# A change to a kernel

A Trainium2 kernel in raw Bass. Each change is traced through the code before it is run; then its result is given, and at the end why.

## The inputs

From the reference program:

~~~python
kernel_name = 'mk_vit_tower_cls_d2_tok_img768_r4_c0331a'
~~~

The reference program's inputs, by name, type and shape:

~~~text
x: float32 [4, 3, 64, 64]
cls_tok: float32 [1, 1, 192]
L0_tok_W0: float32 [64, 48]
L0_tok_b0: float32 [64]
L0_tok_W1: float32 [64, 192]
L0_tok_b1: float32 [64]
L0_tok_W2: float32 [64, 768]
L0_tok_b2: float32 [64]
L0_tok_Wf: float32 [192, 192]
L0_tok_bf: float32 [192]
L0_tok_idx0: int32 [4096]
L0_tok_idx1: int32 [1024]
L0_tok_idx2: int32 [256]
L0_attn_sc_token: float32 [1, 196, 192]
L0_attn_W_qkv: float32 [192, 576]
L0_attn_W_proj: float32 [192, 192]
L0_attn_b_proj: float32 [192]
L0_ffn_phi: float32 [192, 32, 32]
L0_ffn_scale: float32 [1]
L0_ffn_w1: float32 [32, 192, 768]
L0_ffn_b1: float32 [32, 768]
L0_ffn_w2: float32 [32, 768, 192]
L0_ffn_b2: float32 [32, 192]
L1_attn_w_in: float32 [576, 192]
L1_attn_b_in: float32 [576]
L1_attn_w_sf: float32 [576, 3]
L1_attn_b_sf: float32 [576]
L1_attn_h: float32 [48, 512]
L1_attn_norm_w: float32 [192]
L1_attn_w_out: float32 [192, 192]
L1_attn_b_out: float32 [192]
L1_ffn_router_w: float32 [192, 8]
L1_ffn_wi: float32 [8, 192, 768]
L1_ffn_wo: float32 [8, 768, 192]
~~~

## The kernel

This version passes the check below. Parts that the changes do not touch are left out, as marked.

~~~python
from contextlib import ExitStack
import concourse.bass as bass
from concourse import mybir
STAGES = 5
P = 128
B = 4
D = 192
DC = 2
DK = D // DC
NP_ = 256
JT = NP_ // P
TAIL = B * JT
NT = TAIL + 1
L = NP_ + 1
QUAD = 32
LN_EPS = 1e-5
# ... lines 17 to 23 left out
def bc(ap, axis, n):
    v = ap.unsqueeze(axis)
    return v.broadcast_to([*v.shape[:axis], n, *v.shape[axis + 1:]])
class Core:
    def __init__(self, nc, ctx):
        self.nc, self.ctx = nc, ctx
        self.in_stage, self.stage_sems = False, []
        self.ps = ctx.enter_context(nc.psum_tensor("banks", [P, 8, 512], F32))
        self.ident = self.sb("ident", [P, P])
        self.h = self.sb("h", [P, NT, D])
        self.xn = self.sb("xn", [P, NT, D])
        self.xt = self.sb("xt", [DK, DC, NT * P])
        self.stats = self.sb("stats", [P, NT, 6])
        self.mv = self.sb("mv", [P, NT, 2])
        self.veps = self.sb("veps", [P, NT])
        self.half = self.sb("half", [P, NT])
        self.rs = self.sb("rs", [P, NT])
        self.ones = self.sb("ones", [P, P])
        self.s_half, self.s_ones = self.sem("half_ready"), self.sem("ones_ready")
        self.preload = []
        self.s_ident = self.sem("ident_loaded")
    def sb(self, name, shape, dt=F32, ctx=None):
        return (ctx or self.ctx).enter_context(self.nc.sbuf_tensor(name, shape, dt))
    def sem(self, name):
        s = self.nc.alloc_semaphore(name=name)
        if self.in_stage:
            self.stage_sems.append(s)
        return s
class Norm:
    def __init__(self, k, tag):
        self.k = k
        self.stats = k.sem(f"{tag}_norm_stats")
        self.moments = k.sem(f"{tag}_norm_moments")
        self.veps = k.sem(f"{tag}_norm_veps")
        self.rstd = k.sem(f"{tag}_norm_rstd")
        self.normed = k.sem(f"{tag}_norm_normed")
        self.turned = k.sem(f"{tag}_norm_turned")
        self.xt_ready = k.sem(f"{tag}_norm_xt_ready")
    def vector(self, dve):
        k = self.k
        for t in range(NT):
            dve.bn_stats(k.stats[:, t, :], k.h[:, t, :]).then_inc(self.stats, 1)
        for t in range(NT):
            dve.wait_ge(self.stats, t + 1)
            dve.bn_aggr(k.mv[:, t, :], k.stats[:, t, :]).then_inc(self.moments, 1)
        dve.wait_ge(self.moments, NT)
        dve.tensor_scalar(k.veps[:, :], k.mv[:, :, 1], LN_EPS, None, ALU.add).then_inc(self.veps, 1)
        dve.wait_ge(self.rstd, 1)
        for t in range(NT):
            dve.tensor_scalar(k.xn[:, t, :], k.h[:, t, :], k.mv[:, t, 0:1], k.rs[:, t:t + 1],
                              ALU.subtract, ALU.mult).then_inc(self.normed, 1)
    def gpsimd(self, pool):
        k = self.k
        pool.wait_ge(self.veps, 1)
        pool.tensor_tensor(k.rs[:, :], k.veps[:, :], k.half[:, :], ALU.pow).then_inc(self.rstd, 1)
    def tensor(self, pe, src_ready=None):
        k = self.k
        src_ready = src_ready or self.normed
        for t in range(NT):
            pe.wait_ge(src_ready, t + 1)
            for c in range(DC):
                at = (t % 2) * 2 * P + c * P
                mm = pe.transpose(k.ps[0:DK, t // 2, at:at + P], k.xn[:, t, c * DK:(c + 1) * DK],
                                  k.ident[:, :])
            mm.then_inc(self.turned, 1)
    def scalar(self, act):
        k = self.k
        for g in range((NT + 1) // 2):
            n = min(2, NT - 2 * g)
            act.wait_ge(self.turned, 2 * g + n)
            act.activation(
                k.xt[:, :, 2 * g * P:(2 * g + n) * P].rearrange("p c (t q) -> p t c q", t=n),
                k.ps[0:DK, g, 0:2 * n * P].rearrange("p (t c q) -> p t c q", t=n, c=DC),
                ACT.Copy).then_inc(self.xt_ready, 1)
NORM_BANKS = (NT + 1) // 2
# ... lines 99 to 102 left out
def stage_tok(k, a):
    nc, ps = k.nc, k.ps
    with ExitStack() as st:
        def sb(name, shape, dt=F32):
            return k.sb(name, shape, dt, st)
# ... lines 108 to 124 left out
        x2t = sb("x2t", [48, 2, B, P])
        y0t = sb("y0t", [E_TOK, B * NP_])
        y1t = sb("y1t", [E_TOK, B * 64])
# ... lines 128 to 133 stand in the diff
        cls_in = k.sem("tok_cls_loaded")
        got = [k.sem(f"tok_gathered{i}") for i in range(3)]
        got0 = [got[0], k.sem("tok_gathered0b")]
# ... lines 137 to 144 left out
        with nc.Block() as block:
            @block.sync
            def _(sp):
                sp.dma_start(idx2[:, :], a["idx2"]).then_inc(idx_in, 16)
# ... lines 149 to 154 stand in the diff
                sp.dma_start(tb[:, :], a["tb"]).then_inc(w_in, 16)
                sp.dma_start(wf[:, :, :], a["twf"]).then_inc(w_in, 16)
                sp.dma_start(up1[:, :], a["up1"]).then_inc(w_in, 16)
# ... lines 158 to 161 left out
                for b in range(B):
                    sp.dma_start(k.h[QUAD * b:QUAD * b + 1, TAIL, :], a["cls"]).then_inc(cls_in, 16)
                for dst, src, loaded in k.preload:
                    sp.dma_start(dst, src).then_inc(loaded, 16)
                sp.wait_ge(cls_in, 16 * B)
            @block.gpsimd
            def _(pool):
                pool.memset(k.h[:, TAIL, :], 0.0).then_inc(cls_zero, 1)
                pool.memset(k.half[:, :], -0.5).then_inc(k.s_half, 1)
                pool.memset(k.ones[:, :], 1.0).then_inc(k.s_ones, 1)
                pool.wait_ge(idx_in, 48)
                for j in range(2):
                    pool.indirect_dma_start(g2[:, j, :], None, a["x2"],
                                            bass.IndirectOffsetOnAxis(ap=idx2[:, j:j + 1], axis=0)
                                            ).then_inc(got[2], 16)
                for j in range(8):
# ... lines 178 to 183 stand in the diff
                                            ).then_inc(got0[j // G_TOK], 16)
# ... lines 185 to 190 stand in the diff
                        mm = pe.transpose(ps[0:48, j, b * P:(b + 1) * P],
                                          g2[:, j, b * 48:(b + 1) * 48], k.ident[:, :])
                    mm.then_inc(tr2, 1)
                pe.wait_ge(w_in, 16 * (7 + B))
                pe.wait_ge(xt2, 2)
                for g in range(G_TOK):
                    mm = pe.matmul(ps[0:E_TOK, 2, 0:64].rearrange("p (b t) -> p b t", b=B),
# ... lines 198 to 209 stand in the diff
                mm.then_inc(tr1, 1)
                pe.wait_ge(xt1, 1)
                for c in range(2):
                    mm = pe.matmul(ps[0:E_TOK, 2, 256:512].rearrange("p (b t) -> p b t", b=B),
# ... lines 214 to 219 stand in the diff
                mm.then_inc(zm1, 1)
                for i in range(2):
                    pe.wait_ge(by0, i + 1)
                    for b in range(B):
                        mm = pe.transpose(ps[0:48, i, b * P:(b + 1) * P],
                                          g0b[:, i, b, :], k.ident[:, :])
# ... lines 226 to 232 left out
                for t in range(TAIL):
                    b, j = t // JT, t % JT
                    out = ps[:, (3, 4, 6, 7)[b], j * D:(j + 1) * D]
                    pe.wait_ge(yr0[b // 2], 1)
                    pe.matmul(out, y0t[:, t * P:(t + 1) * P], wf[:, 0, :], start=True, stop=False)
                    pe.matmul(out, up1[:, j * P:(j + 1) * P], z1[:, b, :], start=False, stop=False)
                    pe.matmul(out, up2[:, j * P:(j + 1) * P], z2[:, b, :], start=False,
# ... lines 240 to 249 stand in the diff
                                   ps[0:16, 3 + i, 0:2 * D], ACT.Copy).then_inc(zr2, 1)
                act.wait_ge(zm1, 1)
                for i in range(2):
                    act.activation(z1[0:64, 2 * i:2 * i + 2, :].rearrange("p b d -> p (b d)"),
                                   ps[0:64, 6 + i, 0:2 * D], ACT.Copy).then_inc(zr1, 1)
                act.wait_ge(ym0, 2)
                act.activation(y0t[:, 512:1024], ps[0:E_TOK, 5, :], ACT.Identity,
                               bias=tb[:, 0:1]).then_inc(yr0[1], 1)
            @block.vector
            def _(dve):
                dve.wait_ge(ym2, 1)
                dve.tensor_scalar(y2t[:, :], ps[0:E_TOK, 2, 0:64], tb[:, 2:3], None,
                                  ALU.add).then_inc(yr2, 1)
# ... lines 263 to 269 left out
                dve.tensor_scalar(y1t[:, :], ps[0:E_TOK, 2, 256:512], tb[:, 1:2], None,
                                  ALU.add).then_inc(yr1, 1)
# ... lines 272 to 282 left out
                dve.tensor_scalar(y0t[:, 0:512], ps[0:E_TOK, 2, :], tb[:, 0:1], None,
                                  ALU.add).then_inc(yr0[0], 1)
                for b in range(B):
# ... lines 286 to 291 stand in the diff
        @block.sync
        def _(sp):
            for b in range(B):
                sp.dma_start(out[b, 1:L, :].rearrange("(j p) d -> p j d", p=P),
                             k.h[:, JT * b:JT * (b + 1), :]).then_inc(stored, 16)
                sp.dma_start(out[b, 0:1, :], k.h[QUAD * b:QUAD * b + 1, TAIL, :]).then_inc(stored, 16)
            sp.wait_ge(stored, 16 * 2 * B)
HEADS = 12
DH = D // HEADS
# ... lines 301 to 304 left out
VW = QUAD
K_TILES = ((0, P), (P, P), (2 * P, 99), (2 * P + 98, 99))
# ... lines 307 to 309 left out
def alloc_attn(k, a, st):
# ... lines 311 to 314 left out
    k.head_mask = k.sb("head_mask", [P, HC, QUAD], F32, st)
# ... lines 316 to 320 left out
    k.preload += [(dst, a[n], k.s_attn_w) for dst, n in (
# ... lines 322 to 326 left out
def stage_attn(k, a):
    nc, ps = k.nc, k.ps
    with ExitStack() as st:
        def sb(name, shape, dt=F32):
            return k.sb(name, shape, dt, st)
# ... lines 332 to 349 left out
        norm = Norm(k, "attn")
# ... lines 351 to 358 left out
        scored_t, exped, cls_in, pv = (k.sem(f"attn_{n}") for n in ("scores_t", "exp", "cls_columns", "pv"))
# ... lines 360 to 364 left out
        with nc.Block() as block:
            @block.gpsimd
            def _(pool):
# ... lines 368 to 377 left out
                for n in range(CHUNKS):
                    b, c = n // HC, n % HC
                    for i in range(4):
# ... lines 381 to 386 left out
                        at = QUAD * b + 4 * c + g
# ... lines 388 to 396 left out
            def _(pe):
# ... lines 398 to 447 left out
                def scores(n, i):
# ... lines 449 to 451 left out
                    for q in range(2):
                        g = i % 2 * 2 + q
                        row = slice(QUAD * g, QUAD * g + DH)
# ... lines 455 to 467 left out
                def scores_t(n, i):
# ... lines 469 to 473 left out
                    for u in range(2):
                        at, kr = K_TILES[i % 2 * 2 + u]
# ... lines 476 to 506 left out
                def spread(n):
                    pe.wait_ge(rwide_r, n + 1)
                    for j in range(JT):
                        mm = pe.matmul(ps[:, 7, NP_ + j * P:NP_ + (j + 1) * P], rwide[:, n % 2, j, :],
                                       k.ident[:, :], start=True, stop=True)
                    mm.then_inc(rinv_b, 1)
# ... lines 513 to 528 left out
                for t in range(4):
                    at, kr = K_TILES[t]
# ... lines 531 to 560 left out
            def _(act):
                act.wait_ge(k.s_attn_w, 16 * N_ATTN_W)
                act.wait_ge(v3_m, 1)
                for c in range(HC):
                    act.wait_ge(ksc_m, c + 1)
                    act.activation(kt[:, c, :, L:NK], bc(ps[:, 5 + c, 0:SC], 1, B), ACT.Identity,
                                   bias=k.one_row[:, 0:1]).then_inc(ksc_r, 1)
# ... lines 568 to 580 left out
                for b in range(B):
                    for c in range(HC):
                        act.wait_ge(q_m, b * HC + c + 1)
                        act.activation(qt[:, c, b, :], ps[:, c, 0:L], ACT.Copy,
                                       scale=DH ** -0.5).then_inc(q_r, 1)
# ... lines 586 to 597 left out
                for n in range(CHUNKS):
                    for i in range(4):
# ... lines 600 to 603 left out
                        at = 2 + s % 2 * 2
# ... lines 605 to 613 left out
            def _(dve):
# ... lines 615 to 630 left out
                def negmax(n, i):
# ... lines 632 to 635 left out
                    at = QUAD * 2 * p + DH
# ... lines 637 to 647 left out
                for n in range(CHUNKS + 1):
                    for i in range(4):
# ... lines 650 to 656 left out
                        if i == 2 and n >= 1:
                            m = n - 1
                            dve.wait_ge(rinv_b, m + 1)
                            dve.tensor_tensor(ot[:, m // HC % 2, m % HC, :], oc[:, m % 2, 0:NP_],
                                              ps[:, 7, NP_:2 * NP_], ALU.mult).then_inc(ot_r, 1)
                        if i == 3 and n >= 1 and n % HC == 0:
# ... lines 663 to 665 left out
                            dve.tensor_tensor(hh, hh, ps[:, 7, 0:JT * D].rearrange("p (j d) -> p j d", j=JT),
                                              ALU.add).then_inc(h_r, 1)
# ... lines 668 to 672 left out
                dve.tensor_tensor(otc[:, :, 0:P:QUAD], clso[:, :, :].rearrange("p b c -> p c b"),
                                  rcls[:, :].rearrange("p (b c) -> p c b", b=B), ALU.mult).then_inc(otc_r, 1)
                dve.wait_ge(proj_c, 1)
                dve.tensor_tensor(k.h[:, TAIL, :], k.h[:, TAIL, :], ps[:, 5, 0:D],
                                  ALU.add).then_inc(h_r, 1)
def layout_attn(i):
# ... lines 679 to 681 left out
    def quarters(w):
        o = np.zeros((D, HEADS, QUAD), w.dtype)
        o[:, :, :DH] = w.reshape(D, HEADS, DH)
        return rows(o.reshape(D, HC * P))
    w = i["L0_attn_W_qkv"]
    wp = np.zeros((HC, HG4, QUAD, D), np.float32)
    wp[:, :, :DH] = i["L0_attn_W_proj"].reshape(HC, HG4, DH, D)
    wp[0, 0, DH] = i["L0_attn_b_proj"]
    mask = np.zeros((P, HC, QUAD), np.float32)
    for h in range(HEADS):
        mask[QUAD * (h % 4):QUAD * (h % 4) + DH, h // 4, h] = 1
    row = np.arange(P)
    sums = (row[:, None] == row[None, :] // QUAD * QUAD + DH).astype(np.float32)
    return {
        "wq": quarters(w[:, 0:D]), "wk": quarters(w[:, D:2 * D]), "wv": rows(w[:, 2 * D:]),
# ... lines 697 to 699 left out
        "one_row": (row % QUAD == DH).astype(np.float32).reshape(P, 1),
    }
EX = 32
SL = 32
ES = EX * SL
HID = 768
HJ = HID // P
R = P // SL
# ... lines 708 to 724 stand in the diff
        slots = k.sb("slots", [DK, DC, EX, B * SL], F32, st)
        cwt = k.sb("combine_t", [P, EC, NT * P], F32, st)
        cst = k.sb("expert_share_t", [EX, NT * P], F32, st)
        soft_dispatch(k, a, slots, cwt, cst)
        soft_experts(k, a, slots, cwt, cst)
# ... lines 730 to 747 stand in the diff
        se = sb("se", [P, NT, EX])
        fs = sb("fs", [P, NT, EX])
# ... lines 750 to 882 stand in the diff
                    act.activation(cst[:, c * 512:c * 512 + w], ps[0:EX, c, 0:w],
# ... lines 884 to 926 stand in the diff
                    dve.scalar_tensor_tensor(fs[:, t, :], f0[:, t, :], 1.0, se[:, t, :], ALU.mult,
                                             ALU.mult, accum_out=z[:, t:t + 1]).then_inc(fs_r, 1)
# ... lines 929 to 945 stand in the diff
        hid = k.sb("hid", [P, 2, HJ, P], F32, st)
        eo = k.sb("eo", [P, B, EC, D], F32, st)
        l1, gelu, l2, eo_r, used, comb, comb_c, added = (
            k.sem(f"soft_{n}") for n in ("layer1", "gelu", "layer2", "eo_ready", "weights_used",
                                         "combined", "combined_cls", "h_added"))
        FREE = R * B
        with nc.Block() as block:
            @block.sync
            def _(sp):
                with sp.Fori(1, EC) as i:
# ... lines 956 to 960 left out
            def _(pe):
                def layer1(i, r):
                    pe.wait_ge(k.s_w[r], i * 32 + 32)
                    for j in range(HJ):
                        for d in range(DC):
                            rhs = slots[:, d, ds(i * R + r, 1), :].rearrange("p e n -> p (e n)")
# ... lines 967 to 988 left out
                pe.wait_ge(eo_r, FREE + EX * B)
                for t in range(TAIL):
                    out = ps[:, t // 2, (t % 2) * D:(t % 2 + 1) * D]
                    col = slice(t * P, (t + 1) * P)
                    for e in range(EC):
                        pe.matmul(out, cwt[:, e, col], eo[:, t // JT, e, :], start=e == 0, stop=False)
                    pe.matmul(out, cst[:, col], k.b2[:, :], start=False, stop=True).then_inc(comb, 1)
                for b in range(B):
                    at = TAIL * P + QUAD * b
# ... lines 998 to 1002 left out
            def _(act):
                with act.Fori(0, EC) as i:
                    for r in range(R):
                        for j in range(HJ):
                            if j % 3 == 0:
                                act.wait_ge(l1, (i * R + r) * 2 + j // 3 + 1)
                            ins = act.activation(
                                hid[:, r % 2, j, :],
                                ps[:, 2 * (r % 2) + j // 3, (j % 3) * P:(j % 3 + 1) * P], ACT.Gelu,
                                bias=k.b1[:, ds(i * R + r, 1), j])
# ... lines 1013 to 1015 left out
            def _(dve):
# ... lines 1017 to 1043 left out
CH = 4
UC = 6
HG = 8
NG = NH // HG
# ... lines 1048 to 1051 left out
GP_ = HG // 2
HROWS = 2 * NG
RMS_EPS = 1e-6
class Mixer:
    def __init__(self, k, st):
        def sb(name, shape):
            return k.sb(f"hy_{name}", shape, F32, st)
        self.x0d = k.nc.dram_tensor("x0_rows", (2, DK, B, L), F32, kind="Internal").ap()
        self.x1, self.v = (sb(n, [P, JT, NH * B * CH]) for n in ("x1", "v"))
        self.x1c, self.vc = (sb(n, [P, CH * B]) for n in ("x1_cls", "v_cls"))
        self.band = sb("band", [P, 2, HG, BANDW])
        self.xrep = sb("x0_spread", [P, 2, GP_, L])
        self.hrow = sb("row", [P, L])
        self.own = sb("own_pair", [P, NG, 2])
        self.sel = sb("sel", [P, GP_, P])
        self.band_in = [k.sem(f"hy_band_loaded{r}") for r in range(2)]
        self.xrep_in = [k.sem(f"hy_x0_loaded{r}") for r in range(2)]
        self.const_in = k.sem("hy_mix_consts_loaded")
    def load_band(self, sp, a, g):
        sp.dma_start(self.band[:, g % 2, :, :], a["hband"][g]).then_inc(self.band_in[g % 2], 16)
    def load_x0(self, sp, g):
        for u in range(GP_):
            row = 2 * CH * (g * GP_ + u)
# ... lines 1075 to 1082 left out
def hyena_inputs(k, a, x):
    nc, ps = k.nc, k.ps
    with ExitStack() as st:
        def sb(name, shape, dt=F32):
            return k.sb(name, shape, dt, st)
# ... lines 1088 to 1095 left out
        norm = Norm(k, "hy")
# ... lines 1097 to 1100 left out
        with nc.Block() as block:
            @block.sync
            def _(sp):
# ... lines 1104 to 1119 left out
            def _(pool):
# ... lines 1121 to 1123 left out
            def _(pe):
# ... lines 1125 to 1141 left out
                def turn(q):
                    pe.wait_ge(c2, q + 1)
                    if q >= 3:
                        pe.wait_ge(xr, 2 * (q - 2))
                    for j in range(JT):
                        for b in range(B):
                            mm = pe.transpose(ps[:, 6 + j, b * DK:(b + 1) * DK],
                                              uc[:, q - 2, b, 1 + j * P:1 + (j + 1) * P],
                                              k.ident[0:DK, 0:DK])
                    mm.then_inc(tm, 1)
# ... lines 1152 to 1225 left out
    nc, ps = k.nc, k.ps
# ... lines 1227 to 1231 left out
        def sb(name, shape, dt=F32):
            return k.sb(name, shape, dt, st)
# ... lines 1234 to 1326 left out
                def squares(c):
                    pe.wait_ge(ysq_r, c + 1)
                    if c == 0:
                        pe.matmul(ps[:, MS, 0:NT], k.ident[:, :], zero[:, :], start=True, stop=False)
                    for t in range(JT):
                        pe.matmul(ps[:, MS, t * B:(t + 1) * B], ysq[:, c, 1 + t * P:1 + (t + 1) * P], image[:, :],
                                  start=False, stop=False)
                    pe.matmul(ps[:, MS, TAIL:NT], tail[:, :], ysq[:, c, 0:1], start=False,
                              stop=c == NG - 1).then_inc(ms_m, 1)
# ... lines 1336 to 1441 left out
    row = np.arange(P)
    spread = (lambda w: np.tile(w.reshape(NG, QUAD, -1).transpose(1, 0, 2), (B, 1, 1)))
# ... lines 1444 to 1470 left out
    nc, ps = k.nc, k.ps
    with ExitStack() as st:
        def sb(name, shape, dt=F32):
            return k.sb(name, shape, dt, st)
        rw = sb("router_w", [DK, DC, SE])
        tri = sb("before", [P, P])
# ... lines 1477 to 1508 left out
        norm = Norm(k, "switch")
# ... lines 1510 to 1517 left out
        xt_m, xt_r, h_m, h_a, h_v, ht_m, ht_a, ht_v, y_m, y_r, added = (
            k.sem(f"switch_{n}") for n in ("x_turned", "xt_ready", "layer1", "relu_left", "relu_right",
                                           "h_turned", "ht_left", "ht_right", "layer2", "y_ready", "added"))
# ... lines 1521 to 1585 left out
                def turn_x(i, r):
                    pe.wait_ge(xs_in[r], i * 16 + 16)
                    for d in range(DC):
                        mm = pe.transpose(ps[0:DK, 0, d * P:(d + 1) * P], xs[r][:, d * DK:(d + 1) * DK],
                                          k.ident[:, :])
                    mm.then_inc(xt_m, 1)
# ... lines 1592 to 1823 left out
~~~

## The check

Each version is built for the chip and then run in the instruction-level simulator with its race detector on. The run must end, and the outputs must be finite and agree with the reference within bounds. A version can fail by a data race, a semaphore race, a deadlock, NaN or inf, wrong values, a read of memory that it has not written, or a refusal by the build. The simulator fills memory that was never written with NaN and refuses most reads of bytes that still belong to an earlier tile.

## Change 1, to the kernel above

~~~diff
--- before.py
+++ after.py
@@ -128,6 +128,7 @@
         y2t = sb("y2t", [E_TOK, B * 16])
         z1 = sb("z1", [E_TOK + 1, B, D])
         z2 = sb("z2", [16, B, D])
+        phi = Phi(k, a, sb)
         idx_in = k.sem("tok_idx_loaded")
         w_in = k.sem("tok_weights_loaded")
         cls_zero = k.sem("tok_cls_rows_zero")
@@ -149,6 +150,7 @@
                 sp.dma_start(idx1[:, :], a["idx1"]).then_inc(idx_in, 16)
                 sp.dma_start(idx0[:, :], a["idx0"]).then_inc(idx_in, 16)
                 sp.dma_start(k.ident[:, :], a["ident"]).then_inc(k.s_ident, 16)
+                phi.load(sp)
                 sp.dma_start(w2[:, :, :], a["tw2"]).then_inc(w_in, 16)
                 sp.dma_start(w1[:, :, :], a["tw1"]).then_inc(w_in, 16)
                 sp.dma_start(w0[:, :], a["tw0"]).then_inc(w_in, 16)
@@ -178,6 +180,7 @@
                     pool.indirect_dma_start(g1[:, j, :], None, a["x1"],
                                             bass.IndirectOffsetOnAxis(ap=idx1[:, j:j + 1], axis=0)
                                             ).then_inc(got[1], 16)
+                phi.rnorms(pool)
                 for j in range(32):
                     pool.indirect_dma_start(g0[:, j // G_TOK, j % G_TOK, :], None, a["x0"],
                                             bass.IndirectOffsetOnAxis(ap=idx0[:, j:j + 1], axis=0)
@@ -185,6 +188,7 @@
             @block.tensor
             def _(pe):
                 pe.wait_ge(k.s_ident, 16)
+                phi.column_sums(pe, 5)
                 pe.wait_ge(got[2], 32)
                 for j in range(2):
                     for b in range(B):
@@ -198,12 +202,14 @@
                                    w2[:, g, :], x2t[:, g // 8, :, (g % 8) * 16:(g % 8 + 1) * 16],
                                    start=g == 0, stop=g == G_TOK - 1)
                 mm.then_inc(ym2, 1)
+                phi.spread(pe, 6)
                 pe.wait_ge(yr2, 1)
                 for b in range(B):
                     mm = pe.matmul(ps[0:16, 3 + b // 2, (b % 2) * D:(b % 2 + 1) * D],
                                    y2t[:, b * 16:(b + 1) * 16], wf[:, 2, :], start=True, stop=True)
                 mm.then_inc(zm2, 1)
                 pe.wait_ge(by1, 1)
+                pe.wait_ge(phi.ss_r, 1)
                 for b in range(B):
                     mm = pe.transpose(ps[0:96, 5, b * P:(b + 1) * P],
                                       g1b[:, b, :], k.ident[:, :])
@@ -214,6 +220,7 @@
                                    w1[:, c, :], x1t[:, :, c, :], start=c == 0, stop=c == 1)
                 mm.then_inc(ym1, 1)
                 pe.wait_ge(yr1, 1)
+                pe.wait_ge(phi.wide_r, 2)
                 for b in range(B):
                     mm = pe.matmul(ps[0:64, 6 + b // 2, (b % 2) * D:(b % 2 + 1) * D],
                                    y1t[:, b * 64:(b + 1) * 64], wf[:, 1, :], start=True, stop=True)
@@ -240,10 +247,14 @@
                               stop=True).then_inc(hm, 1)
             @block.scalar
             def _(act):
+                phi.squares(act)
+                phi.copy_sums(act, 5)
                 for i in range(2):
                     act.wait_ge(tr2, i + 1)
                     act.activation(x2t[:, i, :, :].rearrange("p b q -> p (b q)"), ps[0:48, i, :],
                                    ACT.Copy).then_inc(xt2, 1)
+                phi.diagonals(act)
+                phi.copy_factor(act, 6)
                 act.wait_ge(zm2, 1)
                 for i in range(2):
                     act.activation(z2[:, 2 * i:2 * i + 2, :].rearrange("p b d -> p (b d)"),
@@ -286,6 +297,7 @@
                     dve.wait_ge(hm, JT * (b + 1))
                     dve.tensor_copy(k.h[:, JT * b:JT * b + JT, :].rearrange("p t d -> p (t d)"),
                                     ps[:, (3, 4, 6, 7)[b], 0:JT * D]).then_inc(hr, 1)
+                phi.scale(dve)
 def store(k, out):
     stored = k.sem("out_stored")
     with k.nc.Block() as block:
@@ -708,17 +720,86 @@
 EC = EX // R
 L2_TINY = 1e-24
 def alloc_soft(k, a, st):
+    k.phi = k.sb("phi", [DK, DC, ES], F32, st)
     k.w1 = [k.sb(f"soft_w1_{r}", [DK, DC, HID], F32, st) for r in range(R)]
     k.w2 = [k.sb(f"soft_w2_{r}", [P, HJ, D], F32, st) for r in range(R)]
     k.b1 = k.sb("soft_b1", [P, EX, HJ], F32, st)
     k.b2 = k.sb("soft_b2", [EX, D], F32, st)
-    k.scale = k.sb("soft_scale", [DK, 1], F32, st)
+    k.scale = k.sb("soft_scale", [P, 1], F32, st)
+    k.s_phi = k.sem("soft_phi_loaded")
+    k.s_phi_unit = k.sem("soft_phi_unit")
     k.s_w = [k.sem(f"soft_w_loaded{r}") for r in range(R)]
     k.s_soft = k.sem("soft_small_loaded")
-    k.preload += [(k.b1[:, :, :], a["sb1"], k.s_soft), (k.b2[:, :], a["sb2"], k.s_soft),
-                  (k.scale[:, :], a["sscale"].broadcast_to([DK, 1]), k.s_soft)]
+    k.preload += [(k.b1[:, :, :], a["sb1"], k.s_soft), (k.b2[:, :], a["sb2"], k.s_soft)]
     for r in range(R):
         k.preload += [(k.w1[r][:, :, :], a["sw1"][r], k.s_w[r]), (k.w2[r][:, :, :], a["sw2"][r], k.s_w[r])]
+class Phi:
+    def __init__(self, k, a, sb):
+        self.k, self.a = k, a
+        self.sq = sb("phi_squares", [DK, DC, ES])
+        self.ss = sb("phi_ss", [P, EC])
+        self.ssm = sb("phi_ss_max", [P, EC])
+        self.rn = sb("phi_rnorm", [P, EC])
+        self.rs = sb("phi_rnorm_scaled", [P, EC])
+        self.diag = sb("phi_diag", [P, EC, P])
+        self.wide = sb("phi_factor", [DK, ES])
+        self.sq_r, self.ss_m, self.ss_r, self.ssm_r, self.rn_r, self.rs_r, self.diag_r, self.wide_m, self.wide_r = (
+            k.sem(f"phi_{n}") for n in ("squares", "ss", "ss_copied", "ss_max", "rnorm", "rnorm_scaled",
+                                        "diag", "spread", "factor"))
+    def load(self, sp):
+        k = self.k
+        sp.dma_start(k.phi[:, :, :], self.a["phi"]).then_inc(k.s_phi, 16)
+        sp.dma_start(k.scale[:, :], self.a["sscale"].broadcast_to([P, 1])).then_inc(k.s_phi, 16)
+    def squares(self, act):
+        act.wait_ge(self.k.s_phi, 32)
+        for d in range(DC):
+            act.activation(self.sq[:, d, :], self.k.phi[:, d, :], ACT.Square).then_inc(self.sq_r, 1)
+    def column_sums(self, pe, bank):
+        k = self.k
+        pe.wait_ge(k.s_ones, 1)
+        pe.wait_ge(self.sq_r, DC)
+        for e in range(EC):
+            for d in range(DC):
+                mm = pe.matmul(k.ps[:, bank, e:e + 1], self.sq[:, d, e * P:(e + 1) * P], k.ones[0:DK, 0:1],
+                               start=d == 0, stop=d == DC - 1)
+        mm.then_inc(self.ss_m, 1)
+    def copy_sums(self, act, bank):
+        act.wait_ge(self.ss_m, 1)
+        act.activation(self.ss[:, :], self.k.ps[:, bank, 0:EC], ACT.Copy).then_inc(self.ss_r, 1)
+    def rnorms(self, pool):
+        k = self.k
+        pool.wait_ge(self.ss_r, 1)
+        pool.tensor_scalar(self.ssm[:, :], self.ss[:, :], L2_TINY, None, ALU.max).then_inc(self.ssm_r, 1)
+        pool.wait_ge(self.ssm_r, 1)
+        pool.wait_ge(k.s_half, 1)
+        pool.tensor_tensor(self.rn[:, :], self.ssm[:, :], k.half[:, 0:EC], ALU.pow).then_inc(self.rn_r, 1)
+    def diagonals(self, act):
+        k = self.k
+        act.wait_ge(self.rn_r, 1)
+        act.activation(self.rs[:, :], self.rn[:, :], ACT.Copy, scale=k.scale[:, 0:1]).then_inc(self.rs_r, 1)
+        act.wait_ge(self.rs_r, 1)
+        act.wait_ge(k.s_ident, 16)
+        for e in range(EC):
+            act.activation(self.diag[:, e, :], k.ident[:, :], ACT.Copy, scale=self.rs[:, e:e + 1]
+                           ).then_inc(self.diag_r, 1)
+    def spread(self, pe, bank):
+        k = self.k
+        pe.wait_ge(self.diag_r, EC)
+        for c in range(2):
+            mm = pe.matmul(k.ps[0:DK, bank + c, :], k.ones[:, 0:DK],
+                           self.diag[:, 4 * c:4 * c + 4, :].rearrange("p e q -> p (e q)"), start=True, stop=True)
+        mm.then_inc(self.wide_m, 1)
+    def copy_factor(self, act, bank):
+        act.wait_ge(self.wide_m, 1)
+        for c in range(2):
+            act.activation(self.wide[:, c * 512:(c + 1) * 512], self.k.ps[0:DK, bank + c, :],
+                           ACT.Copy).then_inc(self.wide_r, 1)
+    def scale(self, dve):
+        dve.wait_ge(self.wide_r, 2)
+        dve.wait_ge(self.sq_r, DC)
+        for d in range(DC):
+            dve.tensor_tensor(self.k.phi[:, d, :], self.k.phi[:, d, :], self.wide[:, :],
+                              ALU.mult).then_inc(self.k.s_phi_unit, 1)
 def stage_soft(k, a):
     nc, ps = k.nc, k.ps
     with ExitStack() as st:
@@ -730,18 +811,19 @@
 def soft_dispatch(k, a, slots, cwt, cst):
     nc, ps = k.nc, k.ps
     ORDER = [TAIL, *range(TAIL)]
+    DWR = 4
+    EXR = 3
+    cls_rows = nc.dram_tensor("dispatch_cls", (B, ES), F32, kind="Internal").ap()
     with ExitStack() as st:
         def sb(name, shape, dt=F32):
             return k.sb(name, shape, dt, st)
-        phi = sb("phi", [DK, DC, ES])
-        ex = sb("ex", [P, 2, ES])
-        dw = sb("dw", [P, 3, ES])
-        dwc = sb("dwc", [P, ES])
+        ex = sb("ex", [P, EXR, ES])
+        dw = sb("dw", [P, DWR, ES])
+        dwb = sb("dwc_spread", [DK, B, ES])
         cw = sb("cw", [P, 2, ES])
-        half = sb("half_wide", [DK, ES])
-        ss = sb("ss", [P, NT])
-        ssm = sb("ssm", [P, NT])
-        rn = sb("rn", [P, NT])
+        dwc = cw[:, 1, :]
+        vmin = sb("variance_floor", [P, NT])
+        vd = sb("sum_of_squares", [P, NT])
         me = sb("me", [P, NT, EX])
         ngm = sb("ngm", [P, NT])
         f0 = sb("f0", [P, NT, EX])
@@ -750,133 +832,145 @@
         z = sb("z", [P, NT])
         zi = sb("zi", [P, NT])
         g = sb("g", [P, NT, EX])
-        f = sb("f", [P, NT, EX])
-        cs = sb("cs", [P, NT, EX])
-        sq = ex
-        pn = cw[0:DK, 0, :]
-        pr = cw[0:DK, 1, :]
-        norm = Norm(k, "soft")
-        phi_in = k.sem("soft_phi_loaded")
-        half_r, sq_r, colsum, pn_r, pr_r, ph1, phin = (
-            k.sem(f"soft_{n}") for n in ("half", "squares", "colsum", "phi_norms", "phi_rnorms",
-                                         "phi_unit", "phi_ready"))
-        ss_r, ssm_r, rn_r, xl_r = (k.sem(f"soft_{n}") for n in ("ss", "ssm", "rn", "unit"))
+        stats_r, moments, vmin_r, vd_r, rstd, normed, turned, xt_r = (
+            k.sem(f"soft_norm_{n}") for n in ("stats", "moments", "floor", "squares", "rstd", "normed",
+                                              "turned", "xt_ready"))
         logit, me_r, ngm_r, sub, exped, f0_r = (
             k.sem(f"soft_{n}") for n in ("logits", "expert_max", "max", "shifted", "exp", "max_factor"))
         se_r, fs_r, zi_r, f_r, cs_r, dw_r, cw_r, g_r = (
             k.sem(f"soft_{n}") for n in ("sums", "weighted_sums", "zinv", "f", "share", "dw", "cw", "g"))
-        cw_t, cwt_r, sl_m, sl_r, cs_t, cst_r = (
+        cw_t, cwt_r, sl_m, sl_r, cs_t, cst_r, dwc_out, dwb_in = (
             k.sem(f"soft_{n}") for n in ("cw_turned", "cwt_ready", "slots_product", "slots_ready",
-                                         "share_turned", "share_ready"))
+                                         "share_turned", "share_ready", "cls_stored", "cls_spread"))
+        def quarters(n):
+            return [] if n < 3 else [4 * ((n - 3) // 2) + 2 * ((n - 3) % 2) + q for q in range(2)]
         with nc.Block() as block:
             @block.sync
             def _(sp):
-                sp.dma_start(phi[:, :, :], a["phi"]).then_inc(phi_in, 16)
+                sp.wait_ge(dw_r, 1)
+                for b in range(B):
+                    sp.dma_start(cls_rows[b:b + 1, :], cw[QUAD * b:QUAD * b + 1, 1, :]).then_inc(dwc_out, 16)
+                sp.wait_ge(dwc_out, 16 * B)
+                sp.dma_start(dwb[:, :, :], bass.AP(tensor=cls_rows.tensor, offset=0,
+                                                   ap=[[0, DK], [ES, B], [1, ES]])).then_inc(dwb_in, 16)
+                sp.wait_ge(dwb_in, 16)
             @block.gpsimd
             def _(pool):
-                pool.memset(half[:, :], -0.5).then_inc(half_r, 1)
-                norm.gpsimd(pool)
-                pool.wait_ge(half_r, 1)
-                pool.wait_ge(pn_r, 1)
-                pool.tensor_tensor(pr, pn, half[:, :], ALU.pow).then_inc(pr_r, 1)
-                pool.wait_ge(ssm_r, 1)
-                pool.tensor_tensor(rn[:, :], ssm[:, :], k.half[:, :], ALU.pow).then_inc(rn_r, 1)
+                pool.wait_ge(vd_r, 1)
+                pool.tensor_tensor(k.rs[:, :], vd[:, :], k.half[:, :], ALU.pow).then_inc(rstd, 1)
                 for n, t in enumerate(ORDER):
                     pool.wait_ge(f_r, n + 1)
-                    if n == 0:
-                        pool.wait_ge(phin, DC)
+                    if n == 1:
+                        pool.wait_ge(dwc_out, 16 * B)
                     if n >= 2:
                         pool.wait_ge(cw_t, n - 1)
                     pool.tensor_tensor(cw[:, n % 2, :].rearrange("p (e s) -> p e s", e=EX),
-                                       ex[:, n % 2, :].rearrange("p (e s) -> p e s", e=EX),
-                                       bc(f[:, t, :], 2, SL), ALU.mult).then_inc(cw_r, 1)
+                                       ex[:, n % EXR, :].rearrange("p (e s) -> p e s", e=EX),
+                                       bc(f0[:, t, :], 2, SL), ALU.mult).then_inc(cw_r, 1)
             @block.tensor
             def _(pe):
-                pe.wait_ge(sq_r, 2)
-                for c in range(2):
-                    for d in range(DC):
-                        mm = pe.matmul(ps[0:DK, 5 + c, :], k.ones[0:DK, 0:DK],
-                                       sq[0:DK, d, c * 512:(c + 1) * 512], start=d == 0, stop=d == DC - 1)
-                mm.then_inc(colsum, 1)
-                norm.tensor(pe, xl_r)
-                pe.wait_ge(phin, DC)
-                pe.wait_ge(norm.xt_ready, NORM_BANKS)
+                def turn_x(n):
+                    t, bank = ORDER[n], 4 + n % 4
+                    pe.wait_ge(normed, n + 1)
+                    if n >= 4:
+                        pe.wait_ge(xt_r, n - 3)
+                    for c in range(DC):
+                        at = c * P
+                        mm = pe.transpose(ps[0:DK, bank, at:at + P], k.xn[:, t, c * DK:(c + 1) * DK], k.ident[:, :])
+                    mm.then_inc(turned, 1)
                 def logits(n):
                     t = ORDER[n]
+                    pe.wait_ge(xt_r, n + 1)
                     if n >= 2:
                         pe.wait_ge(sub, n - 1)
                     for c in range(2):
                         for d in range(DC):
                             mm = pe.matmul(ps[:, 2 * (n % 2) + c, :], k.xt[:, d, t * P:(t + 1) * P],
-                                           phi[:, d, c * 512:(c + 1) * 512], start=d == 0, stop=d == DC - 1)
+                                           k.phi[:, d, c * 512:(c + 1) * 512], start=d == 0, stop=d == DC - 1)
                     mm.then_inc(logit, 1)
                 def turn(n):
                     pe.wait_ge(cw_r, n + 1)
+                    if n == 0:
+                        pe.wait_ge(xt_r, NT)
                     if n >= 1:
                         pe.wait_ge(cwt_r, 2 * n)
                     for e in range(EC):
                         mm = pe.transpose(ps[:, 4 + e // 4, (e % 4) * P:(e % 4 + 1) * P],
                                           cw[:, n % 2, e * P:(e + 1) * P], k.ident[:, :])
                     mm.then_inc(cw_t, 1)
-                def slot_inputs(b):
+                def slot_inputs(m):
+                    b, d, c = m // 4, m % 4 // 2, m % 2
                     pe.wait_ge(dw_r, 2 * b + 3)
-                    for q in range(4):
-                        d, c = q // 2, q % 2
-                        m = 4 * b + q
-                        if m >= 2:
-                            pe.wait_ge(sl_r, m - 1)
-                        out = ps[0:DK, 6 + m % 2, :]
-                        dim, col = slice(d * DK, (d + 1) * DK), slice(c * 512, (c + 1) * 512)
-                        for j in range(JT):
-                            pe.matmul(out, k.xn[:, 2 * b + j, dim], dw[:, (2 * b + j) % 3, col],
-                                      start=j == 0, stop=False)
-                        row = slice(QUAD * b, QUAD * b + 1)
-                        pe.matmul(out, k.xn[row, TAIL, dim], dwc[row, col], start=False,
-                                  stop=True).then_inc(sl_m, 1)
+                    if m < 2:
+                        pe.wait_ge(xt_r, NT)
+                    else:
+                        pe.wait_ge(sl_r, m - 1)
+                    for j in range(JT):
+                        mm = pe.matmul(ps[0:DK, 6 + m % 2, :], k.xn[:, 2 * b + j, d * DK:(d + 1) * DK],
+                                       dw[:, (2 * b + j) % DWR, c * 512:(c + 1) * 512], start=j == 0, stop=j == JT - 1)
+                    mm.then_inc(sl_m, 1)
+                pe.wait_ge(k.s_phi_unit, DC)
+                for _ in range(4):
+                    pe.matmul(ps[:, 2, :], k.ident[0:DK, :], k.phi[:, 0, 0:512], start=True, stop=True)
+                for n in range(4):
+                    turn_x(n)
                 logits(0)
+                for n in range(4, NT):
+                    turn_x(n)
                 logits(1)
                 for n in range(NT):
-                    turn(n)
                     if n + 2 < NT:
                         logits(n + 2)
-                    if n >= 2 and n % 2 == 0:
-                        slot_inputs(n // 2 - 1)
+                    if n >= 1:
+                        turn(n - 1)
+                    for m in quarters(n):
+                        slot_inputs(m)
+                for m in quarters(NT):
+                    slot_inputs(m)
+                turn(NT - 1)
+                for m in quarters(NT + 1):
+                    slot_inputs(m)
                 pe.wait_ge(cs_r, NT)
                 for t in range(NT):
-                    mm = pe.transpose(ps[0:EX, t // 4, (t % 4) * P:(t % 4 + 1) * P], cs[:, t, :],
+                    mm = pe.transpose(ps[0:EX, t // 4, (t % 4) * P:(t % 4 + 1) * P], fs[:, t, :],
                                       k.ident[:, :])
                 mm.then_inc(cs_t, 1)
             @block.scalar
             def _(act):
-                act.wait_ge(phi_in, 16)
-                for d in range(DC):
-                    act.activation(sq[0:DK, d, :], phi[:, d, :], ACT.Square).then_inc(sq_r, 1)
-                for t in range(NT):
-                    act.wait_ge(norm.normed, t + 1)
-                    act.activation(dw[:, 0, 0:D], k.xn[:, t, :], ACT.Square,
-                                   accum_out=ss[:, t:t + 1]).then_inc(ss_r, 1)
-                    act.wait_ge(ss_r, t + 1)
-                norm.scalar(act)
-                for n in range(NT):
+                def copy_xt(n):
+                    t, bank = ORDER[n], 4 + n % 4
+                    act.wait_ge(turned, n + 1)
+                    act.activation(k.xt[:, :, t * P:(t + 1) * P],
+                                   ps[0:DK, bank, 0:2 * P].rearrange("p (c q) -> p c q", c=DC),
+                                   ACT.Copy).then_inc(xt_r, 1)
+                def exps(n):
                     t = ORDER[n]
                     act.wait_ge(sub, n + 1)
-                    act.activation(ex[:, n % 2, :], ex[:, n % 2, :], ACT.Exp).then_inc(exped, 1)
+                    act.activation(ex[:, n % EXR, :], ex[:, n % EXR, :], ACT.Exp).then_inc(exped, 1)
                     act.wait_ge(ngm_r, n + 1)
-                    act.activation(f0[:, t, :], me[:, t, :], ACT.Exp,
-                                   bias=ngm[:, t:t + 1]).then_inc(f0_r, 1)
+                    act.activation(f0[:, t, :], me[:, t, :], ACT.Exp, bias=ngm[:, t:t + 1]).then_inc(f0_r, 1)
+                def factors(n):
+                    t = ORDER[n]
+                    act.wait_ge(zi_r, n + 1)
+                    act.activation(f0[:, t, :], f0[:, t, :], ACT.Copy, scale=zi[:, t:t + 1]).then_inc(f_r, 1)
+                    act.activation(fs[:, t, :], fs[:, t, :], ACT.Copy, scale=zi[:, t:t + 1]).then_inc(cs_r, 1)
+                def copy_cwt(n):
+                    t = ORDER[n]
                     act.wait_ge(cw_t, n + 1)
                     for c in range(2):
                         act.activation(cwt[:, 4 * c:4 * c + 4, t * P:(t + 1) * P],
                                        ps[:, 4 + c, :].rearrange("p (e q) -> p e q", e=4),
                                        ACT.Copy).then_inc(cwt_r, 1)
-                    if n >= 2 and n % 2 == 0:
-                        b = n // 2 - 1
-                        for q in range(4):
-                            d, c = q // 2, q % 2
-                            act.wait_ge(sl_m, 4 * b + q + 1)
-                            act.activation(slots[:, d, c * 16:(c + 1) * 16, b * SL:(b + 1) * SL],
-                                           ps[0:DK, 6 + (4 * b + q) % 2, :].rearrange(
-                                               "p (e s) -> p e s", e=16), ACT.Copy).then_inc(sl_r, 1)
+                for n in range(NT):
+                    copy_xt(n)
+                exps(0)
+                for n in range(NT):
+                    if n + 1 < NT:
+                        exps(n + 1)
+                    factors(n)
+                    if n >= 1:
+                        copy_cwt(n - 1)
+                copy_cwt(NT - 1)
                 act.wait_ge(cs_t, 1)
                 for c in range(3):
                     w = min(512, NT * P - c * 512)
@@ -884,43 +978,37 @@
                                    ACT.Copy).then_inc(cst_r, 1)
             @block.vector
             def _(dve):
-                dve.wait_ge(colsum, 1)
-                dve.tensor_scalar(pn, ps[0:DK, 5:7, :].rearrange("p c n -> p (c n)"), L2_TINY, None,
-                                  ALU.max).then_inc(pn_r, 1)
-                dve.wait_ge(phi_in, 16)
-                dve.wait_ge(k.s_soft, 48)
-                norm.vector(dve)
-                dve.wait_ge(ss_r, NT)
-                dve.tensor_scalar(ssm[:, :], ss[:, :], L2_TINY, None, ALU.max).then_inc(ssm_r, 1)
-                dve.wait_ge(pr_r, 1)
-                for d in range(DC):
-                    dve.scalar_tensor_tensor(phi[:, d, :], phi[:, d, :], k.scale[:, 0:1], pr,
-                                             ALU.mult, ALU.mult).then_inc(phin, 1)
-                dve.wait_ge(rn_r, 1)
-                for t in range(NT):
-                    dve.tensor_scalar(k.xn[:, t, :], k.xn[:, t, :], rn[:, t:t + 1], None,
-                                      ALU.mult).then_inc(xl_r, 1)
+                for n, t in enumerate(ORDER):
+                    dve.bn_stats(k.stats[:, t, :], k.h[:, t, :]).then_inc(stats_r, 1)
+                for n, t in enumerate(ORDER):
+                    dve.wait_ge(stats_r, n + 1)
+                    dve.bn_aggr(k.mv[:, t, :], k.stats[:, t, :]).then_inc(moments, 1)
+                dve.wait_ge(moments, NT)
+                dve.tensor_scalar(vmin[:, :], k.mv[:, :, 1], L2_TINY, L2_TINY * LN_EPS, ALU.mult,
+                                  ALU.add).then_inc(vmin_r, 1)
+                dve.wait_ge(vmin_r, 1)
+                dve.scalar_tensor_tensor(vd[:, :], k.mv[:, :, 1], float(D), vmin[:, :], ALU.mult,
+                                         ALU.max).then_inc(vd_r, 1)
+                dve.wait_ge(rstd, 1)
+                for t in ORDER:
+                    dve.tensor_scalar(k.xn[:, t, :], k.h[:, t, :], k.mv[:, t, 0:1], k.rs[:, t:t + 1],
+                                      ALU.subtract, ALU.mult).then_inc(normed, 1)
                 def shift(n):
                     t = ORDER[n]
                     dve.wait_ge(logit, n + 1)
                     x = ps[:, 2 * (n % 2):2 * (n % 2) + 2, :].rearrange("p c (e s) -> p (c e) s", s=SL)
                     dve.tensor_reduce(me[:, t, :], x, AXX, ALU.max).then_inc(me_r, 1)
                     dve.wait_ge(me_r, n + 1)
-                    if n >= 2:
-                        dve.wait_ge(cw_r, n - 1)
-                    else:
-                        dve.wait_ge(colsum, 1)
-                    dve.tensor_tensor(ex[:, n % 2, :].rearrange("p (e s) -> p e s", e=EX), x,
+                    if n >= EXR:
+                        dve.wait_ge(cw_r, n - EXR + 1)
+                    dve.tensor_tensor(ex[:, n % EXR, :].rearrange("p (e s) -> p e s", e=EX), x,
                                       bc(me[:, t, :], 2, SL), ALU.subtract).then_inc(sub, 1)
                     dve.tensor_reduce(ngm[:, t:t + 1], me[:, t, :], AXX, ALU.max,
                                       negate=True).then_inc(ngm_r, 1)
-                shift(0)
-                for n in range(NT):
+                def weights(n):
                     t = ORDER[n]
-                    if n + 1 < NT:
-                        shift(n + 1)
                     dve.wait_ge(exped, n + 1)
-                    e3 = ex[:, n % 2, :].rearrange("p (e s) -> p e s", e=EX)
+                    e3 = ex[:, n % EXR, :].rearrange("p (e s) -> p e s", e=EX)
                     dve.tensor_reduce(se[:, t, :], e3, AXX, ALU.add).then_inc(se_r, 1)
                     dve.wait_ge(se_r, n + 1)
                     dve.wait_ge(f0_r, n + 1)
@@ -929,17 +1017,32 @@
                     dve.reciprocal(g[:, t, :], se[:, t, :]).then_inc(g_r, 1)
                     dve.wait_ge(fs_r, n + 1)
                     dve.reciprocal(zi[:, t:t + 1], z[:, t:t + 1]).then_inc(zi_r, 1)
-                    dve.wait_ge(zi_r, n + 1)
-                    dve.tensor_scalar(f[:, t, :], f0[:, t, :], zi[:, t:t + 1], None,
-                                      ALU.mult).then_inc(f_r, 1)
-                    dve.tensor_scalar(cs[:, t, :], fs[:, t, :], zi[:, t:t + 1], None,
-                                      ALU.mult).then_inc(cs_r, 1)
                     dve.wait_ge(g_r, n + 1)
-                    if n >= 4:
-                        dve.wait_ge(sl_m, 4 * ((t - 3) // 2) + 4)
-                    dst = dwc[:, :] if t == TAIL else dw[:, t % 3, :]
+                    if n >= 1 + DWR:
+                        dve.wait_ge(sl_m, 4 * ((t - DWR) // 2) + 4)
+                    dst = dwc if t == TAIL else dw[:, t % DWR, :]
                     dve.tensor_tensor(dst.rearrange("p (e s) -> p e s", e=EX), e3,
                                       bc(g[:, t, :], 2, SL), ALU.mult).then_inc(dw_r, 1)
+                def copy_slots(m):
+                    b, d, c = m // 4, m % 4 // 2, m % 2
+                    dve.wait_ge(sl_m, m + 1)
+                    dve.wait_ge(dwb_in, 16)
+                    dve.wait_ge(xt_r, NT)
+                    at = TAIL * P + QUAD * b
+                    dve.scalar_tensor_tensor(
+                        slots[:, d, c * 16:(c + 1) * 16, b * SL:(b + 1) * SL],
+                        dwb[:, b, c * 512:(c + 1) * 512].rearrange("p (e s) -> p e s", e=16),
+                        k.xt[:, d, at:at + 1],
+                        ps[0:DK, 6 + m % 2, :].rearrange("p (e s) -> p e s", e=16),
+                        ALU.mult, ALU.add).then_inc(sl_r, 1)
+                shift(0)
+                for n in range(NT + 2):
+                    if n + 1 < NT:
+                        shift(n + 1)
+                    if n < NT:
+                        weights(n)
+                    for m in quarters(n):
+                        copy_slots(m)
 def soft_experts(k, a, slots, cwt, cst):
     nc, ps = k.nc, k.ps
     with ExitStack() as st:
~~~

### Trace

1. Hunks in order.
- Stage tok, setup and SP: a `Phi` object is built, and two loads (phi, scale) go on `k.s_phi`.
- Pool: `rnorms` goes between the g1 and g0 gathers.
- PE: `column_sums` in bank 5 and `spread` in banks 6 and 7, with new waits on `ss_r` and `wide_r`.
- ACT: `squares`, `copy_sums`, `diagonals`, `copy_factor`. DVE: `phi.scale` last.
- `alloc_soft`: adds `k.phi`, `s_phi`, `s_phi_unit`; scale becomes [P,1] and leaves the preload, so `s_soft` gets two DMAs instead of three.
- `soft_dispatch`: `ex` has 3 slots, `dw` 4; `dwc` aliases `cw[:, 1, :]`; `dwb` comes back through DRAM; the norm is fused, slot copies move to DVE and factors to ACT. The old DVE head, with `dve.wait_ge(k.s_soft, 48)`, is removed.

2. Phi in tok, bank 5. PE writes columns 0..7 in eight closed start/stop pairs, K=96, M=128, N=1. ACT reads after `ss_m`. The next printed writer of bank 5 is the g1b transposes, behind `pe.wait_ge(phi.ss_r, 1)`. Closed.

3. Banks 6 and 7. `spread` waits `diag_r` 8 and gives `ones.T @ diag`, so column e*128+q holds rs[q,e], the layout of `ss`. ACT copies after `wide_m`; the zm1 matmuls wait `wide_r` 2. Is there a cycle? ACT needs `rn_r` from Pool, Pool needs `ss_r`, ACT gives that before any tr2 wait, and PE gives `ss_m` before `got[2]`. ACT then stops at `wide_m`, which PE reaches after `xt2`, already given by ACT. No cycle.

4. Phi operands. `ssm` to `rn` is ordered by `ssm_r`, `rs` to `diag` by `rs_r`. `k.half` waits `s_half`, `k.ones` waits `s_ones`. `scale(dve)` overwrites phi after `sq_r` 2. All are SBUF for Pool, and the per-partition scale on ACTIVATE is the pointer operand the Trainium skill's ScalarE page describes. Closed.

5. Norm. For an all-zero row, vmin is 1e-29 and vd is 1e-29; rs is about 3e14, and xn is 0 times that, which is 0. For other rows max(192·var, 1e-24·(var+eps)) matches normalising the LN output by its L2 norm with the floor. Finite and equal.

6. Turns of x. turn_x(0..3) use banks 4..7; turn_x(4) waits xt_r 1, turn_x(8) waits xt_r 5. ACT copies all nine before `exps(0)`. The four warm-up matmuls write bank 2, later rewritten by logits(1) on the same PE with start; nobody reads between. Closed.

7. `ex` with three slots: shift(3) waits cw_r 1, shift(5) waits cw_r 3, shift(8) waits cw_r 6. Pool's read of slot n%3 from trip n-3 is the (n-2)th increment. Closed.

8. `dwc` alias: DVE writes `cw[:,1,:]` at weights(0), SP reads after dw_r 1, and Pool's n=1 write waits `dwc_out` 64. Pool n=0 writes slot 0. The DRAM readback waits the same 64. `copy_slots` waits `dwb_in` 16. Closed.

9. `dw` with four slots. weights(5) is tile 4, slot 0, waiting sl_m 4. PE's trip n=4 runs slot_inputs 2 and 3; they wait sl_r 1 and 2, given by DVE at n=3. That PE trip also needs logits(6) with sub 5 (shift(4), DVE n=3) and turn(3) with cw_r 4 (factors(3), zi_r 4 from DVE n=3). No cycle. weights(7), tile 6, waits sl_m 8, from PE n=6. weights(8), tile 7, waits 4*(3//2)+4 = 8. Last: quarters(9) = 12,13 need dw_r 9; turn(8) needs cw_r 9; quarters(10) = 14,15. DVE runs n=9 and 10 to match.

10. In-place `f0` and `fs` on ACT: factors waits zi_r n+1, which follows DVE's wait on fs_r, which follows f0_r. Pool reads f0 after `f_r`; PE transposes fs after `cs_r` 9. The final transposes in banks 0..2 come after every `sub`. Closed.

11. Space in soft_dispatch from the printed allocations, bytes per partition:
- Core: 24460.
- alloc_soft: 8192+24576+18432+768+768+4 = 52740.
- slots, cwt, cst: 32768+36864+4608 = 74240.
- Dispatch: 12288+16384+16384+8192+5760+180 = 59188.

The sum is 210628, against about 208 KiB. It fits by about 2,000 if no unseen allocation is live; tok and attn totals cannot be formed.

12. Removed waits. `colsum`, `phi_in`, `pn_r`, `pr_r`, `phin` go with their producers, and PE now waits `s_phi_unit`. `k.s_soft` is different: its remaining producers are the preload DMAs of `k.b1` and `k.b2`. Who waits for them now? The dispatch DVE wait of 48 was the only printed wait on `s_soft`, and the block end after it carried that order to soft_experts. No added line waits on `s_soft`.

13. The readers remain. In soft_experts ACT starts directly with `act.Fori`, waits only on `l1`, and reads `bias=k.b1[:, ds(i * R + r, 1), j]`. PE reads `k.b2[:, :]` after `eo_r`. Could `l1` carry the order? `layer1` waits `k.s_w[r]` for w1 and w2, which follow b1 and b2 in the preload on SP. The DMA page of the Trainium skill says completion is not FIFO per issuing engine, and a later DMA's full count says nothing about an earlier one's other engines. So `s_w` does not order b1's bytes.

14. Does the tok block wait for preloads? Its last printed SP wait is `sp.wait_ge(cls_in, 16 * B)`, another semaphore. Some soft_experts lines are left out. A wait there unchanged at 48 could never be met by two increments of 16; the printed lines show none.

15. Weighing: the tok insertion, the rings and the in-place factors close. The fault met first in the printed code is the read of `k.b1` by ACT's Gelu with nothing ordering it after its DMA, and then `k.b2` on PE. In time the loads have long landed, so values would be right and only the race detector would object. The forecast is a data race on `b1`. The doubts are a detector that orders DMAs of one queue, or an unseen wait, which at 48 would hang.

Verdict before the run: it fails with a data race (chance of passing: 27 in 100).

### Result

The version passed the check. It also gave the right result on a Trainium2 chip.

## Why change 1 passed

A near version failed with a data race:

~~~text
PsumBankConflict: PSUM bank conflict (core 0): Activation READ(banks) and the earlier PE WRITE(banks) both use PSUM bank 4, partitions 0-31, and nothing orders them: the earlier instruction is PE instruction #792 and engine Activation is only synchronized with PE instructions through #790.
Prior Instruction I-2247 :  PE Matmult out=[dt.float32@banks_set+2432:[[4096, 96], [1, 128]]] in=[dt.float32@ident_set:[[128, 128], [1, 128]], dt.float32@xn_set+96:[[1728, 128], [1, 96]]] start_tensor_calc=True stop_tensor_calc=True is_transpose=True tile_size=(128, 128) tile_position=(0, 0)  update:S[soft_norm_turned]++1
[cut]
~~~

From that version to this one:

~~~diff
--- before.py
+++ after.py
@@ -871,13 +871,15 @@
             def _(pe):
                 def turn_x(n):
-                    t, bank = ORDER[n], (4 + n // 2 if n < 8 else 3)
+                    t, bank = ORDER[n], 4 + n % 4
                     pe.wait_ge(normed, n + 1)
+                    if n >= 4:
+                        pe.wait_ge(xt_r, n - 3)
                     for c in range(DC):
-                        at = (n % 2) * 2 * P + c * P
+                        at = c * P
                         mm = pe.transpose(ps[0:DK, bank, at:at + P], k.xn[:, t, c * DK:(c + 1) * DK], k.ident[:, :])
                     mm.then_inc(turned, 1)
                 def logits(n):
                     t = ORDER[n]
-                    pe.wait_ge(xt_r, n + 1 if n != 1 else NT)
+                    pe.wait_ge(xt_r, n + 1)
                     if n >= 2:
                         pe.wait_ge(sub, n - 1)
@@ -889,4 +891,6 @@
                 def turn(n):
                     pe.wait_ge(cw_r, n + 1)
+                    if n == 0:
+                        pe.wait_ge(xt_r, NT)
                     if n >= 1:
                         pe.wait_ge(cwt_r, 2 * n)
@@ -898,5 +902,7 @@
                     b, d, c = m // 4, m % 4 // 2, m % 2
                     pe.wait_ge(dw_r, 2 * b + 3)
-                    if m >= 2:
+                    if m < 2:
+                        pe.wait_ge(xt_r, NT)
+                    else:
                         pe.wait_ge(sl_r, m - 1)
                     for j in range(JT):
@@ -933,8 +939,8 @@
             def _(act):
                 def copy_xt(n):
-                    t, bank, at = ORDER[n], (4 + n // 2 if n < 8 else 3), n % 2 * 2 * P
+                    t, bank = ORDER[n], 4 + n % 4
                     act.wait_ge(turned, n + 1)
                     act.activation(k.xt[:, :, t * P:(t + 1) * P],
-                                   ps[0:DK, bank, at:at + 2 * P].rearrange("p (c q) -> p c q", c=DC),
+                                   ps[0:DK, bank, 0:2 * P].rearrange("p (c q) -> p c q", c=DC),
                                    ACT.Copy).then_inc(xt_r, 1)
                 def exps(n):
~~~

The easiest place to break is the x turns: PE fills a PSUM bank while ACT empties it. Here `t, bank = ORDER[n], 4 + n % 4` gives any four consecutive turns four different banks, and `pe.wait_ge(xt_r, n - 3)` holds turn_x(4) until copy 1 of nine is done, turn_x(8) until copy 5.

The near version used `4 + n // 2`, two tiles per bank. Its message names a PE transpose at `banks_set+2432` from `xn_set+96`: 2048 + 256 + 128, hence bank 4, n=1, second half. ACT was synchronised only through #790, likely turn_x(0), so the ACT read is likely copy_xt(0), at other columns of that bank. The rule comes from the message and the Trainium skill's PSUM page: two engines in one bank and quadrant need ordering, even at disjoint columns.

Later writers keep it too. Near, logits(1) waited for all nine copies; now `turn(0)` (banks 4, 5) and slot_inputs(0), (1) (banks 6, 7) carry `pe.wait_ge(xt_r, NT)`. With turn_x(8) out of bank 3, logits(n) needs only `n + 1`.

The trace in hindsight. Steps 13 and 15 went wrong, while step 12's reading of the printed lines holds: "nothing ordering it after its DMA" was a finding about `k.b1` that the run did not report. Step 13 weighed the chain that the printed code shows, but dropped it by a rule stated too widely: b1 and b2 precede w1 and w2 in `k.preload` on one SP queue, layer1 waits `k.s_w[r]`, and ACT waits `l1`. Whether the checker counts that queue order, or an unseen wait covers b1, no run pins. The DMA page's no-FIFO rule still stands for the chip, but its case is a later DMA on fewer engines than the earlier one. By the same page each engine's increment lands only after every earlier write of that engine, and a 128- or 96-partition tile uses all 16 engines, so a full `k.s_w[r]` count may cover b1 and b2; the layouts on the DRAM side, which also set the engine count, are not printed. Step 14's unchanged wait at 48 is ruled out by the pass.

Step 6 recounts correctly (xt_r 1 and 5) but closes without quoting the `pe.wait_ge(xt_r, NT)` lines that guard banks 4 to 7 against later writers. The other counts hold, 210628 bytes included.

To carry over. When transposes and their copies are pipelined tile by tile, check bank by bank, not by column, that each PE write and each ACT copy of that bank are ordered, one waiting for the other, including the next phase's first writers. When a DMA wait is removed, follow later waits on the same queue, and how many engines each DMA uses, before forecasting a race, and keep the checker's verdict apart from the chip's rule.
